# Transformer block with token mixing, quantized causal attention and top-two experts

A Trainium2 kernel in raw Bass, and a series of changes to it. Each change is traced through the code, then its result is given.

The kernel takes 4096 tokens as 32 tiles of 128, grouped into eight groups of four. Each engine runs its own queue, and a software pipeline gives iteration `it` of TensorE work from groups `it` down to `it - 3`: first mix, quantization and projections, scores, attention output, then second mix and routing. The helper `wait` turns a group number into a semaphore threshold, and buffers such as `kx`, `bd2` and `sc` alternate between two copies guarded by such waits. TensorE writes eight PSUM banks that several steps share, ScalarE and VectorE empty them, and GpSimd and DMA queues do the spreading and scattering. A second loop then runs 79 expert tiles over the routed rows, and a last step combines the two expert outputs of each token.

## The inputs

The reference program's inputs, by name, type and shape:

~~~text
x: float32 [128, 32, 256]
itok_B_0_7: int32 [128]
itok_B_1_198: int32 [128]
L0_cond_weights: float32 [8, 32, 32]
L0_attn_wq: float32 [256, 256]
L0_attn_wk: float32 [256, 256]
L0_attn_wv: float32 [256, 256]
L0_attn_wp: float32 [256, 256]
L0_cond2_weights: float32 [200, 32, 32]
L0_ffn_router_w: float32 [256, 16]
L0_ffn_gate_w: float32 [16, 256, 96]
L0_ffn_up_w: float32 [16, 256, 96]
L0_ffn_down_w: float32 [16, 96, 256]
~~~

## The kernel

This version passes the check below. Parts that the changes do not touch are left out, as marked.

~~~python
import concourse.bass as bass
from concourse import mybir
from contextlib import ExitStack
P = 128
BATCH, SEQ, D = 128, 32, 256
TOKENS = BATCH * SEQ
TILES = TOKENS // P
TG = 4
GROUPS = TILES // TG
GT = TG * P
BT = P // SEQ
KC = D // P
H, HD = 16, 16
HC = P // HD
VW = HD + 1
SLOTS = 4
E, F, TOPK = 16, 96, 2
ROW = D + 2
PITCH = TOKENS + P
EXPERT_TILES = (TOKENS * TOPK + E * (P - 1)) // P
LOADED = 28
LAG = 3
DEEP = 8
TF = 2
FIN = TILES // TF
PADS = 16
EPS = 1e-5
AMAX_MIN = 1e-5 * EPS ** 0.5
MAGIC = 1.5 * 2.0 ** 23
QMAX = 127.0
NEG = -1e37
C_MIN = 1e-25
STAGES = 4
Y_ROWS = TOKENS * TOPK
# ... lines 35 to 38 left out
ALU = mybir.AluOpType
ACT = mybir.ActivationFunctionType
AX = mybir.AxisListType
def build(nc, x, sub, cond, w_mix1, wq, wk, wv, wp, w_mix2, w_router, w_gate, w_up, w_down, out):
    with ExitStack() as ctx:
        build_in(ctx, nc, x, sub, cond, w_mix1, wq, wk, wv, wp, w_mix2, w_router, w_gate, w_up, w_down, out)
def build_in(ctx, nc, x, sub, cond, w_mix1, wq, wk, wv, wp, w_mix2, w_router, w_gate, w_up, w_down, out):
    def sb(name, shape, dt=fp32):
        return ctx.enter_context(nc.sbuf_tensor(name, shape, dt))
    def sem(name):
        return ctx.enter_context(nc.semaphore(name))
    mix_d = [nc.dram_tensor(f"mix{i}_d", [BATCH, SEQ * SEQ], fp32, kind="Internal").ap() for i in range(2)]
    v_d = nc.dram_tensor("v_d", [GT, H * VW], fp32, kind="Internal").ap()
    routed = nc.dram_tensor("routed", [E * PITCH, ROW], fp32, kind="Internal").ap()
    y_d = nc.dram_tensor("y_d", [Y_ROWS, D], fp32, kind="Internal").ap()
    X = sb("X", [P, TILES, D])
    arena = sb("arena", [P, 2 * KC * HC * GT])
    KX_WORDS = KC * HC * GT
    kx = [arena[:, i * KX_WORDS:(i + 1) * KX_WORDS].rearrange("p (c h t) -> p c h t", c=KC, h=HC) for i in range(2)]
    vx = sb("vx", [P, TG * BT, SLOTS, SLOTS * VW])
    ids = sb("ids", [P, 2], i32)
    bd1 = [sb(f"bd1_{i}", [P, TG, BT, SEQ]) for i in range(2)]
    bd2 = [sb(f"bd2_{i}", [P, TG, BT, SEQ]) for i in range(2)]
    w_nat = X[:, 16:24, :].rearrange("p (w o) d -> p w o d", w=4)
    w_z = X[:, 24:32, :].rearrange("p (w o) d -> p w o d", w=4)
    w_q = X[:, 12:16, :].rearrange("p t d -> p (t d)").bitcast(bf16).rearrange("p (w o d) -> p w o d", w=4, o=KC)
    wT = sb("wT", [P, 4, KC, D], bf16)
    wabs = sb("wabs", [P, 4])
    am = sb("am", [P, 4])
    am_eps = sb("am_eps", [P, 4])
    am_inv = sb("am_inv", [P, 4])
    c_qk = sb("c_qk", [P, 2])
    rw = sb("rw", [P, KC, E])
    ident = sb("ident", [P, P])
    ident_b = sb("ident_b", [P, P], bf16)
    ones = sb("ones", [P, P])
    ones_b = sb("ones_b", [P, P], bf16)
    before = sb("before", [P, P], bf16)
    warm = sb("warm", [P, 1])
    causal = sb("causal", [P, SEQ])
    causal_b = sb("causal_b", [P, SEQ], bf16)
    seen = sb("seen", [P, BT, SEQ])
    own = sb("own", [P, BT])
    half = sb("half", [P, 2, TG])
# ... lines 83 to 123 left out
    GU_WORDS, DW_WORDS, PAD_WORDS = KC * E * 2 * F, E * D, PADS * ROW
    gu = arena[:, 0:GU_WORDS].rearrange("p (c e f) -> p c e f", c=KC, e=E)
    dw = arena[0:F, GU_WORDS:GU_WORDS + DW_WORDS].rearrange("p (e d) -> p e d", e=E)
    PAD_AT = GU_WORDS + DW_WORDS
    pad = arena[:, PAD_AT:PAD_AT + PAD_WORDS].rearrange("p (k r) -> p k r", r=ROW)
    FIN_WORDS = TF * TOPK * D
    fin = [arena[:, i * FIN_WORDS:(i + 1) * FIN_WORDS].rearrange("p (t k d) -> p t k d", t=TF, k=TOPK) for i in range(FIN)]
    xe = [hrow[:, 0, i // TOPK, i % TOPK, :] for i in range(DEEP)]
    xeT = [qT[0][:, i, 0:D].rearrange("p (c t) -> p c t", c=KC) for i in range(2)]
    sg = [kT[:, 0, i * F:(i + 1) * F] for i in range(2)]
    hh = [kT[:, 1, i * F:(i + 1) * F] for i in range(2)]
    hhT = [sc[i][:, :, :].rearrange("p h j -> p (h j)")[0:F, 0:P] for i in range(2)]
    ye = [cen[:, i // TG, i % TG, :] for i in range(DEEP)]
    di = sb("di", [P, DEEP], i32)
# ... lines 138 to 140 left out
    pad_i = sb("pad_i", [P, 1], i32)
    sel = sb("sel", [P, E])
    cnt = sb("cnt", [P, E])
    cum = [sb(f"cum{i}", [P, E // 2 + E]) for i in range(2)]
    tile_no = sb("tile_no", [P, EXPERT_TILES])
    live = sb("live", [P, EXPERT_TILES])
    kp = sb("kp", [P, EXPERT_TILES])
    past = arena[:, PAD_AT + PAD_WORDS:PAD_AT + PAD_WORDS + EXPERT_TILES * E].rearrange("p (k e) -> p k e", e=E)
    skip = vx[:, :, :, :].rearrange("p n s r -> p (n s r)")[:, 0:EXPERT_TILES * E].rearrange("p (k e) -> p k e", e=E)
    ek = sb("ek", [P, EXPERT_TILES])
    first_row = sb("first_row", [P, EXPERT_TILES], i32)
    expert_of = sb("expert_of", [P, EXPERT_TILES + DEEP], i32)
    bank = [ctx.enter_context(nc.psum_tensor(f"bank{i}", [P, 512], fp32)) for i in range(8)]
    ps_a, ps_q, ps_k, ps_pt, ps_o, ps_c = bank[0], bank[1], bank[2], bank[5], bank[6], bank[7]
    ps_s = [bank[3], bank[4]]
    ps_h = [ps_c, ps_a]
    ids_in, w_in, rw_in = sem("ids_in"), sem("w_in"), sem("rw_in")
    mix_got, mix_put, bd1_in, bd2_in = [[sem(f"{n}{i}") for i in range(m)] for n, m in (("mix_got", 2), ("mix_put", 3), ("bd1_in", 2), ("bd2_in", 2))]
    x_in = [sem("x_in0"), sem("x_in1")]
    const_ok, bdz_ok, vxz_ok, zero0_ok, zero1_ok = [sem(n) for n in ("const_ok", "bdz_ok", "vxz_ok", "zero0_ok", "zero1_ok")]
    wabs_ok, am_sum, am_ok, wT_ps, wT_ok = [sem(n) for n in ("wabs_ok", "am_sum", "am_ok", "wT_ps", "wT_ok")]
    causal_ok = sem("causal_ok")
    y_ready, var_ok, rstd_ok, centred, s1_ok, z1_ok = [sem(n) for n in ("y_ready", "var_ok", "rstd_ok", "centred", "s1_ok", "z1_ok")]
    o_var_ok, o_rstd_ok, o_centred, mul_ok, sp_ok, z2_ok = [sem(n) for n in ("o_var_ok", "o_rstd_ok", "o_centred", "mul_ok", "sp_ok", "z2_ok")]
    xqT_ready, xqT_copied, srow_ready, srow_copied = [sem(n) for n in ("xqT_ready", "xqT_copied", "srow_ready", "srow_copied")]
    q_ready, q_copied, k_ready, k_scaled, v_ready, v_copied = [sem(n) for n in ("q_ready", "q_copied", "k_ready", "k_scaled", "v_ready", "v_copied")]
    kx_in, v_put, vx_in = sem("kx_in"), sem("v_put"), sem("vx_in")
    sc_ready, sc_copied, mx_ok, sub_ok, exp_ok = [sem(n) for n in ("sc_ready", "sc_copied", "mx_ok", "sub_ok", "exp_ok")]
    pT_ready, pT_copied, o_ready, o_ok = [sem(n) for n in ("pT_ready", "pT_copied", "o_ready", "o_ok")]
    oqT_ready, oqT_copied, proj_ready, x1_ok, h_ready, h_copied = [sem(n) for n in ("oqT_ready", "oqT_copied", "proj_ready", "x1_ok", "h_ready", "h_copied")]
    hT_ready, hT_copied, rt_ready, second_ok, rt_read, ratio_ok, both_ok, meta_ok, rank_ready, rank_used, pos_ok = [
        sem(n) for n in ("hT_ready", "hT_copied", "rt_ready", "second_ok", "rt_read", "ratio_ok", "both_ok", "meta_ok", "rank_ready", "rank_used", "pos_ok")]
# ... lines 173 to 182 left out
    def wait(eng, s, g, per_group, nth, lag=0):
        if isinstance(g, int) and g < lag:
            return
        eng.wait_ge(s, (g - lag) * per_group + nth)
    def absent(g):
        return not 0 <= g < GROUPS
    def stand(eng):
        eng.sem_inc(passed, 1)
    def since(eng, s, k, ago, first=1):
        if isinstance(k, int) and k < ago:
            return
        eng.wait_ge(s, k - ago + first)
# ... lines 195 to 206 left out
    def put_before(eng, j, i, ago):
        turn = i - 1 if j < ago else i
        if not (isinstance(turn, int) and turn < 1):
            eng.wait_ge(y_put[(j - ago) % DEEP], 16 * turn)
    def registers(eng, name, n, i):
        turn = i if isinstance(i, int) else "n"
        return [eng.alloc_register(f"{name}{m}_{turn}") for m in range(n)]
# ... lines 214 to 218 left out
    with nc.Block() as block:
        @block.sync
        def _(sp):
            sp.dma_start(ids[:, 0:1], sub.unsqueeze(1)).then_inc(ids_in, 16)
            sp.dma_start(ids[:, 1:2], cond.unsqueeze(1)).then_inc(ids_in, 16)
            for i, w in enumerate((wq, wk, wv, wp)):
                sp.dma_start(w_nat[:, i], w.rearrange("(o p) d -> p o d", p=P)).then_inc(w_in, 16)
            def load_x(g):
                sp.dma_start(X[:, g * TG:(g + 1) * TG, :], x_v[:, g * TG:(g + 1) * TG, :]).then_inc(x_in[g % 2], 16)
            def load_bd(dst, i, g, done):
                rows = mix_d[i].rearrange("(t b) (c d) -> b c t d", b=BT, d=SEQ)
                for b in range(BT):
                    sp.dma_start(dst[b * SEQ:(b + 1) * SEQ, :, b, :], rows[b][:, g * TG:(g + 1) * TG, :]).then_inc(done, 16)
            def load_bd1(g):
                if absent(g):
                    return
                wait(sp, y_ready, g, 2, 2, lag=2)
                load_bd(bd1[g % 2], 0, g, bd1_in[g % 2])
            def load_bd2(g):
                if absent(g):
                    return
                if g == 0:
                    sp.wait_ge(mix_put[2], 16)
                    sp.wait_ge(bdz_ok, 2)
                wait(sp, hT_ready, g, 2, 2, lag=2)
                load_bd(bd2[g % 2], 1, g, bd2_in[g % 2])
            def next_x(g):
                if absent(g):
                    return
                if g == 3:
                    sp.wait_ge(wT_ps, 1)
                sp.wait_ge(x_in[g % 2], (g // 2) * 16)
                load_x(g)
            def put_mix(i, t0, t1, part):
                sp.dma_start(mix_d[i][t0 * BT:t1 * BT, :], mix_rows[i][t0 * BT:t1 * BT, :]).then_inc(mix_put[part], 16)
            load_x(0)
            sp.wait_ge(mix_got[0], 16)
            put_mix(0, 0, TG, 0)
# ... lines 257 to 263 left out
            sp.wait_ge(mix_got[1], 16)
            put_mix(1, 0, TILES, 2)
            sp.dma_start(rw[:, :, :], w_router.rearrange("(c p) e -> p c e", p=P)).then_inc(rw_in, 16)
            def spread_k(g):
                if absent(g):
                    return
                wait(sp, k_scaled, g, 2, 2)
                wait(sp, sc_ready, g, TG, TG, lag=2)
                if g < 2:
                    sp.wait_ge((zero0_ok, zero1_ok)[g], 1)
                for h in range(HC):
                    rows = slice(h * HD, (h + 1) * HD)
                    sp.dma_start(kx[g % 2][rows, :, h, :], kT[rows, :, :]).then_inc(kx_in, 16)
            def put_v(g):
                if absent(g):
                    return
                wait(sp, v_copied, g, 2, 2)
                wait(sp, vx_in, g, 16 * SLOTS, 16 * SLOTS, lag=1)
                sp.dma_start(v_rows, v_sb[:, :, :, :].rearrange("p t h r -> p t (h r)")).then_inc(v_put, 16)
            def spread_v(g):
                if absent(g):
                    return
                if g == 0:
                    sp.wait_ge(vxz_ok, 1)
                wait(sp, v_put, g, 16, 16)
                wait(sp, o_ready, g, TG, TG, lag=1)
                for s in range(SLOTS):
                    sp.dma_start(vx[s * SEQ:(s + 1) * SEQ, :, s, :], v_slots[s]).then_inc(vx_in, 16)
            def iteration(it):
                put_v(it - 1)
                spread_v(it - 1)
                load_bd1(it + 2)
                load_bd2(it - 1)
                next_x(it + 2)
                spread_k(it)
# ... lines 299 to 301 left out
            E_PIECE = E // 2
# ... lines 303 to 324 left out
            def load_rows(k, j, i, row):
                if isinstance(k, int) and k >= EXPERT_TILES:
                    return
                since(sp, hh_ok, k, DEEP)
                sp.dma_start(xe[j], routed[bass.ds(row[j], P), :]).then_inc(xe_in[j], 16)
# ... lines 330 to 336 left out
        def _(pool):
# ... lines 338 to 376 left out
            def zero_kx1():
                pool.wait_ge(z1_ok, 1)
                g_.memset(kx[1][:, :, :, :], 0.0).then_inc(zero1_ok, 1)
            def rstd_x(g):
                if absent(g):
                    return
                wait(pool, var_ok, g, 1, 1)
                g_.tensor_tensor(rstd[:, 0, :], veps[:, 0, :], half[:, 0, :], ALU.pow).then_inc(rstd_ok, 1)
            def rstd_o(g):
                if absent(g):
                    return
                wait(pool, o_var_ok, g, 1, 1)
                g_.tensor_tensor(rstd[:, 1, :], veps[:, 1, :], half[:, 1, :], ALU.pow).then_inc(o_rstd_ok, 1)
            def sub_max(g, t):
                if absent(g):
                    return
                wait(pool, mx_ok, g, TG, t + 1)
                g_.tensor_tensor(sc[t % 2][:, :, :], sc[t % 2][:, :, :], mx[t % 2][:, :].unsqueeze(2).to_broadcast([P, H, SEQ]),
                                 ALU.subtract).then_inc(sub_ok, 1)
# ... lines 396 to 404 left out
            def zero_pad():
                pool.wait_ge(sc_ready, TILES)
                g_.memset(pad[:, :, :], 0.0).then_inc(pad_ok, 1)
            def put_pad():
                pool.wait_ge(padi_ok, 1)
                g_.indirect_dma_start(routed, bass.IndirectOffsetOnAxis(ap=pad_i[:, 0:1], axis=0), pad.rearrange("p k r -> p (k r)"), None).then_inc(padded, 16)
# ... lines 411 to 433 left out
            def put_rows(k, j, i, _):
                if isinstance(k, int) and k < 3:
                    return
                since(pool, ye_copied, k, 3)
                stand(pool)
                n = (j - 3) % DEEP
                g_.indirect_dma_start(y_d, bass.IndirectOffsetOnAxis(ap=di[:, n:n + 1], axis=0), ye[n], None,
                                      bounds_check=Y_ROWS - 1, oob_is_err=False).then_inc(y_put[n], 16)
            tiles(pool, put_rows)
        @block.scalar
        def _(act):
            a_ = nc.scalar
            a_.memzero(kx[0][:, :, :, :]).then_inc(zero0_ok, 1)
            a_.memzero(vx[:, :, :, :]).then_inc(vxz_ok, 1)
            def copy_w():
                act.wait_ge(wT_ps, 1)
                for i in range(2):
                    a_.activation(wT[:, 2 * i:2 * i + 2, :, :], ps_s[i][:, :].bitcast(bf16).rearrange("p (w c o) -> p w c o", w=2, c=KC), ACT.Copy).then_inc(wT_ok, 1)
            def centre(g, n):
                if absent(g):
# ... lines 454 to 460 left out
            def centre_o(g):
                if absent(g):
                    return
                wait(act, o_var_ok, g, 1, 1)
                for t in range(TG):
                    last = a_.activation(cen[:, 1, t, :], cen[:, 1, t, :], ACT.Identity, bias=nmean[:, 1, t:t + 1])
                last.then_inc(o_centred, 1)
            def round_o(g):
                if absent(g):
                    return
                wait(act, mul_ok, g, 1, 1)
                for t in range(TG):
                    last = a_.activation(cen[:, 1, t, :], cen[:, 1, t, :], ACT.Copy, bias=MAGIC, scale=mul[:, 1, t:t + 1])
                last.then_inc(z2_ok, 1)
            def copy_x(g, c):
                if absent(g):
                    return
                wait(act, xqT_ready, g, 2, c + 1)
                wait(act, q_ready, g, 2, 2, lag=1)
                wait(act, v_ready, g, 2, 2, lag=1)
                a_.activation(xq[:, c, :], (ps_q, ps_k)[c][:, :], ACT.Copy, bias=-MAGIC).then_inc(xqT_copied, 1)
            def copy_o(g, c):
                if absent(g):
                    return
                wait(act, oqT_ready, g, 2, c + 1)
                wait(act, proj_ready, g, 2, 2, lag=1)
                a_.activation(oq[:, c, :], ps_h[c][:, :], ACT.Copy, bias=-MAGIC).then_inc(oqT_copied, 1)
            def copy_srow(g):
                if absent(g):
                    return
                wait(act, srow_ready, g, 1, 1)
                wait(act, k_scaled, g, 2, 2, lag=1)
                a_.activation(s_row[:, :], ps_a[:, :], ACT.Copy).then_inc(srow_copied, 1)
            def copy_q(g, cc):
                if absent(g):
                    return
                wait(act, q_ready, g, 2, cc + 1)
                wait(act, sc_ready, g, TG, TG, lag=2)
                if g < 2:
                    act.wait_ge(mix_put[g + 1], 16)
                a_.activation(qT[g % 2][:, cc, :], ps_q[:, :], ACT.Copy).then_inc(q_copied, 1)
            def copy_v(g, n):
                if absent(g):
                    return
                wait(act, v_ready, g, 2, n + 1)
                wait(act, s1_ok, g, 1, 1)
                wait(act, v_put, g, 16, 16, lag=1)
                src = (ps_q, ps_k)[n]
                for k in range(2):
                    t = 2 * n + k
                    last = a_.activation(v_sb[:, t, :, 0:HD], src[:, k * D:(k + 1) * D].rearrange("p (h r) -> p h r", h=H), ACT.Copy, scale=s_v[:, t:t + 1])
                last.then_inc(v_copied, 1)
            def copy_scores(g, t):
                if absent(g):
                    return
                wait(act, sc_ready, g, TG, t + 1)
                if t >= 2:
                    wait(act, exp_ok, g, TG, t - 1)
                else:
                    wait(act, exp_ok, g, TG, TG + t - 1, lag=1)
                a_.activation(sc[t % 2][:, :, :].rearrange("p h j -> p (h j)"), ps_s[t % 2][:, :], ACT.Copy).then_inc(sc_copied, 1)
            def exp_(g, t):
                if absent(g):
                    return
                wait(act, sub_ok, g, TG, t + 1)
                wait(act, s1_ok, g, 1, 1)
                if t >= 2:
                    wait(act, pT_ready, g, TG, t - 1)
                else:
                    wait(act, pT_ready, g, TG, TG + t - 1, lag=1)
                a_.activation(pr[t % 2][:, :, :, :].rearrange("p c s j -> p s c j"),
                              sc[t % 2][:, :, :].rearrange("p (s c) j -> p s c j", c=SLOTS), ACT.Exp, scale=s_qk[g % 2][:, t:t + 1]).then_inc(exp_ok, 1)
            def copy_pT(g, t):
                if absent(g):
                    return
                wait(act, pT_ready, g, TG, t + 1)
                if t >= 2:
                    wait(act, o_ready, g, TG, t - 1)
                else:
                    wait(act, o_ready, g, TG, TG + t - 1, lag=1)
                a_.activation(pT[t % 2][:, :, :], ps_pt[:, :].rearrange("p (c i) -> p c i", c=SLOTS), ACT.Copy).then_inc(pT_copied, 1)
            def copy_h(g, n):
                if absent(g):
                    return
                wait(act, h_ready, g, 2, n + 1)
                if g >= 2:
                    act.wait_ge(scattered[g % 2], 16 * TG * TOPK * (g // 2))
                for k in range(TOPK):
                    last = a_.activation(hrow[:, g % 2, 2 * n:2 * n + 2, k, 0:D], ps_a[:, :].rearrange("p (t d) -> p t d", t=2), ACT.Copy)
                last.then_inc(h_copied, 1)
            def copy_hT(g, n):
                if absent(g):
                    return
                wait(act, hT_ready, g, 2, n + 1)
                wait(act, rt_ready, g, 1, 1, lag=1)
                wait(act, h_ready, g, 2, 2, lag=1)
                a_.activation(hT[:, :, 2 * n * P:(2 * n + 2) * P], ps_h[n][:, :].rearrange("p (c t) -> p c t", c=KC), ACT.Copy).then_inc(hT_copied, 1)
            def exp_router(g):
                if absent(g):
                    return
                wait(act, second_ok, g, 1, 1)
                a_.activation(ratio[:, :], second[:, :], ACT.Exp).then_inc(ratio_ok, 1)
            def iteration(it):
                copy_pT(it - 2, 2)
                exp_(it - 2, 3)
                copy_hT(it - 3, 0)
                copy_pT(it - 2, 3)
                copy_hT(it - 3, 1)
                centre(it, 0)
                centre(it, 1)
                if it == 0:
                    copy_w()
                copy_h(it - 3, 0)
                copy_scores(it - 1, 0)
                centre_o(it - 2)
                copy_scores(it - 1, 1)
                copy_h(it - 3, 1)
                copy_x(it, 0)
                copy_x(it, 1)
                exp_(it - 1, 0)
                copy_srow(it)
                exp_router(it - 3)
                copy_v(it, 0)
                copy_scores(it - 1, 2)
                copy_pT(it - 1, 0)
                round_o(it - 2)
                exp_(it - 1, 1)
                copy_q(it, 0)
                copy_o(it - 2, 0)
                copy_o(it - 2, 1)
                copy_scores(it - 1, 3)
                copy_pT(it - 1, 1)
                exp_(it - 1, 2)
                copy_q(it, 1)
                copy_v(it, 1)
            for it in range(GROUPS + STAGES):
                iteration(it)
            act.wait_ge(const_ok, 1)
            a_.activation(warm[:, :], warm[:, :], ACT.Silu)
            def step(k, j, i, _):
                if not (isinstance(k, int) and k >= EXPERT_TILES):
                    since(act, xeT_ready, k, 0)
                    since(act, gu_ready, k, 2)
                    a_.activation(xeT[j % 2], bank[j % 2][:, 0:D].rearrange("p (c t) -> p c t", c=KC), ACT.Copy).then_inc(xeT_copied, 1)
                if not (isinstance(k, int) and not 1 <= k <= EXPERT_TILES):
                    n = (j + 1) % 2
                    since(act, gu_ready, k, 1)
                    since(act, hh_ok, k, 3)
                    a_.activation(sg[n], bank[2 + n][:, 0:F], ACT.Silu).then_inc(silu_ok, 1)
                if not (isinstance(k, int) and k < 3):
                    n = (j - 3) % DEEP
                    since(act, ye_ready, k, 3)
                    put_before(act, j, i, 3)
                    a_.activation(ye[n], bank[6 + n % 2][:, 0:D], ACT.Copy).then_inc(ye_copied, 1)
            tiles(act, step)
            for q in range(FIN):
# ... lines 617 to 619 left out
        def _(dve):
            v = nc.vector
            dve.wait_ge(w_in, 64)
            v.tensor_reduce(wabs[:, :], w_nat[:, :, :, :], AX.XY, ALU.add, apply_absolute_value=True).then_inc(wabs_ok, 1)
            dve.wait_ge(am_sum, 1)
            v.tensor_scalar(am[:, :], bank[0][:, 0:4], 1.0 / (D * D), None, ALU.mult)
# ... lines 626 to 640 left out
            dve.drain()
            v.tensor_scalar(causal_b[:, :], causal[:, :], 1.0, -NEG, ALU.subtract, ALU.mult).then_inc(causal_ok, 1)
            def stats1(g, n):
                if absent(g):
                    return
                wait(dve, y_ready, g, 2, n + 1)
                for t in (2 * n, 2 * n + 1):
                    v.bn_stats(stats[:, 0, t, :], (ps_q, ps_k)[n][:, (t % 2) * D:(t % 2 + 1) * D])
            def moments(g, i, done):
                dve.drain()
                for t in range(TG):
                    v.bn_aggr(mv[:, i, t, :], stats[:, i, t, :])
                dve.drain()
                v.tensor_scalar(nmean[:, i, :], mv[:, i, :, 0], -1.0, None, ALU.mult)
                v.tensor_scalar(veps[:, i, :], mv[:, i, :, 1], EPS, None, ALU.add).then_inc(done, 1)
            def moments_x(g):
                if not absent(g):
                    moments(g, 0, var_ok)
            def moments_o(g):
                if not absent(g):
                    moments(g, 1, o_var_ok)
# ... lines 662 to 670 left out
            def step_x(g):
# ... lines 672 to 679 left out
                v.tensor_scalar(s_qk[g % 2][:, :], s1, c_qk[:, 0:1], HD ** -0.5, ALU.mult, ALU.mult)
                v.tensor_scalar(s_v[:, :], s1, am[:, 2:3], None, ALU.mult).then_inc(s1_ok, 1)
            def round_x(g):
                if absent(g):
                    return
                dve.drain()
                for t in range(TG):
                    last = v.tensor_scalar(cen[:, 0, t, :], cen[:, 0, t, :], mul[:, 0, t:t + 1], MAGIC, ALU.mult, ALU.add)
                last.then_inc(z1_ok, 1)
            def largest_o(g):
                if absent(g):
                    return
                wait(dve, o_centred, g, 1, 1)
                v.tensor_reduce(amax[:, 1, :], cen[:, 1, :, :], AX.X, ALU.max, apply_absolute_value=True)
            def factor_o(g):
                if absent(g):
                    return
                dve.drain()
                v.tensor_scalar(amax[:, 1, :], amax[:, 1, :], AMAX_MIN, 1.0 / QMAX, ALU.max, ALU.mult)
                dve.drain()
                v.reciprocal(mul[:, 1, :], amax[:, 1, :]).then_inc(mul_ok, 1)
            def step_o(g):
                if absent(g):
                    return
                wait(dve, o_rstd_ok, g, 1, 1)
                dve.drain()
                v.tensor_tensor(step_of[:, 1, :], amax[:, 1, :], rstd[:, 1, :], ALU.mult)
                dve.drain()
                v.tensor_scalar(s_p[:, :], step_of[:, 1, :], am[:, 3:4], None, ALU.mult)
            def scale_k(g, cc):
                if absent(g):
                    return
                wait(dve, k_ready, g, 2, cc + 1)
                wait(dve, srow_copied, g, 1, 1)
                wait(dve, kx_in, g, 16 * HC, 16 * HC, lag=1)
                v.tensor_tensor(kT[:, cc, :], ps_k[:, :], s_row[:, :], ALU.mult).then_inc(k_scaled, 1)
            def row_max(g, t):
                if absent(g):
                    return
                wait(dve, sc_copied, g, TG, t + 1)
                if t >= 2:
                    wait(dve, sub_ok, g, TG, t - 1)
                else:
                    wait(dve, sub_ok, g, TG, TG + t - 1, lag=1)
                v.tensor_reduce(mx[t % 2][:, :], sc[t % 2][:, :, :], AX.X, ALU.max).then_inc(mx_ok, 1)
            def norm_o(g, t):
                if absent(g):
# ... lines 727 to 735 left out
            def stats_o(g, t):
                if absent(g):
                    return
                dve.drain()
                v.bn_stats(stats[:, 1, t, :], o_sb[:, t, :])
# ... lines 741 to 750 left out
            def rivals(g):
                if absent(g):
                    return
                wait(dve, rt_ready, g, 1, 1)
                for t in range(TG):
                    v.max(top[:, t, :], ps_c[:, t * E:(t + 1) * E])
                dve.drain()
                v.tensor_tensor(second[:, :], top[:, :, 1], top[:, :, 0], ALU.subtract).then_inc(second_ok, 1)
# ... lines 759 to 782 left out
            def place(g):
# ... lines 784 to 788 left out
                dve.drain()
                v.tensor_tensor(filled[:, :], filled[:, :], ps_a[:, TG * E:(TG + 1) * E], ALU.add).then_inc(rank_used, 1)
                v.tensor_tensor(posh[:, :, :, :], hot[:, :, :, :], pos[:, :, :].unsqueeze(2).to_broadcast([P, TG, TOPK, E]), ALU.mult)
                dve.drain()
# ... lines 793 to 874 left out
            def step(k, j, i, _):
# ... lines 876 to 882 left out
                if not (isinstance(k, int) and not 2 <= k <= EXPERT_TILES + 1):
                    n = j % 2
                    since(dve, hhT_ready, k, 2)
                    since(dve, ye_ready, k, 4)
                    v.tensor_copy(hhT[n], bank[4 + n][0:F, 0:P]).then_inc(hhT_copied, 1)
            tiles(dve, step)
            for q in range(FIN):
# ... lines 890 to 895 left out
        def _(pe):
            t_ = nc.tensor
            pe.wait_ge(wabs_ok, 1)
            pe.wait_ge(const_ok, 1)
            t_.matmul(bank[0][:, 0:4], ones[:, :], wabs[:, :], start=True, stop=True).then_inc(am_sum, 1)
            def transpose_w():
                pe.wait_ge(am_ok, 1)
                for i in range(4):
                    ps = ps_s[i // 2][:, :].bitcast(bf16).rearrange("p (w c o) -> p w c o", w=2, c=KC)
                    for c in range(KC):
                        for o in range(KC):
                            last = t_.transpose(ps[:, i % 2, c, o * P:(o + 1) * P], w_q[:, i, o, c * P:(c + 1) * P], ident_b[:, :])
                last.then_inc(wT_ps, 1)
# ... lines 909 to 922 left out
            def transpose_x(g, c):
                if absent(g):
                    return
                wait(pe, z1_ok, g, 1, 1)
                for t in range(TG):
                    last = t_.transpose((ps_q, ps_k)[c][:, t * P:(t + 1) * P], cen[:, 0, t, c * P:(c + 1) * P], ident[:, :])
                last.then_inc(xqT_ready, 1)
            def transpose_o(g, c):
# ... lines 931 to 937 left out
                else:
                    wait(pe, rank_used, g, 1, 1, lag=1)
                for t in range(TG):
                    last = t_.transpose(ps_h[c][:, t * P:(t + 1) * P], cen[:, 1, t, c * P:(c + 1) * P], ident[:, :])
                last.then_inc(oqT_ready, 1)
            def spread_s(g):
                if absent(g):
                    return
                wait(pe, s1_ok, g, 1, 1)
                wait(pe, srow_copied, g, 1, 1, lag=1)
                wait(pe, h_copied, g, 2, 2, lag=3)
                for t in range(TG):
                    last = t_.transpose(ps_a[:, t * P:(t + 1) * P], s1[:, t:t + 1].to_broadcast([P, P]), ident[:, :])
                last.then_inc(srow_ready, 1)
            def project_T(w, cc, ps, done):
                for c in range(KC):
                    last = t_.matmul(ps[:, :], wT[:, w, c, cc * P:(cc + 1) * P], xq[:, c, :], start=(c == 0), stop=(c == KC - 1))
                last.then_inc(done, 1)
            def project_q(g, cc):
                if absent(g):
                    return
                wait(pe, xqT_copied, g, 2, 2)
                if cc == 0:
                    wait(pe, v_copied, g, 2, 1)
                else:
                    wait(pe, q_copied, g, 2, 1)
                project_T(0, cc, ps_q, q_ready)
            def project_k(g, cc):
                if absent(g):
                    return
                wait(pe, xqT_copied, g, 2, 2)
                if cc == 1:
                    wait(pe, k_scaled, g, 2, 1)
                project_T(1, cc, ps_k, k_ready)
            def project_v(g, n):
                if absent(g):
                    return
                if g == 0:
                    pe.wait_ge(wT_ok, 2)
                wait(pe, xqT_copied, g, 2, 2)
                if n == 1:
                    wait(pe, k_scaled, g, 2, 2)
                for k in range(2):
                    t = 2 * n + k
                    for c in range(KC):
                        last = t_.matmul((ps_q, ps_k)[n][:, k * D:(k + 1) * D], xq[:, c, t * P:(t + 1) * P], wT[:, 2, c, :], start=(c == 0), stop=(c == KC - 1))
                last.then_inc(v_ready, 1)
            def scores(g, t):
                if absent(g):
                    return
                if t == 0:
                    wait(pe, kx_in, g, 16 * HC, 16 * HC)
                    wait(pe, q_copied, g, 2, 2)
                    if g == 0:
                        pe.wait_ge(causal_ok, 1)
                if t >= 2:
                    wait(pe, sc_copied, g, TG, t - 1)
                else:
                    wait(pe, sc_copied, g, TG, TG + t - 1, lag=1)
                t_.matmul(ps_s[t % 2][:, :], ident_b[:, :], causal_b[:, :].unsqueeze(1).to_broadcast([P, H, SEQ]), start=True, stop=False, skip_group_check=True)
                for c in range(KC):
                    for b in range(BT):
                        cols = slice(t * P + b * SEQ, t * P + (b + 1) * SEQ)
                        last = t_.matmul(ps_s[t % 2][b * SEQ:(b + 1) * SEQ, c * HC * SEQ:(c + 1) * HC * SEQ], qT[g % 2][:, c, cols], kx[g % 2][:, c, :, cols],
                                         start=False, stop=True, skip_group_check=True)
                last.then_inc(sc_ready, 1)
            def transpose_p(g, t):
                if absent(g):
                    return
                wait(pe, exp_ok, g, TG, t + 1)
                if t > 0:
                    wait(pe, pT_copied, g, TG, t)
                else:
                    wait(pe, pT_copied, g, TG, TG, lag=1)
                for c in range(SLOTS):
                    last = t_.transpose(ps_pt[:, c * P:(c + 1) * P], pr[t % 2][:, c, :, :].rearrange("p s j -> p (s j)"), ident[:, :])
                last.then_inc(pT_ready, 1)
            def attend(g, t):
                if absent(g):
                    return
                wait(pe, pT_copied, g, TG, t + 1)
                if t == 0:
                    wait(pe, vx_in, g, 16 * SLOTS, 16 * SLOTS)
                    wait(pe, o_ok, g, TG, TG, lag=1)
                else:
                    wait(pe, o_ok, g, TG, t)
                o = ps_o[:, 0:H * VW].rearrange("p (s c r) -> p s c r", s=SLOTS, c=SLOTS)
                for c in range(SLOTS):
                    for b in range(BT):
                        last = t_.matmul(o[b * SEQ:(b + 1) * SEQ, :, c, :], pT[t % 2][:, c, b * SEQ:(b + 1) * SEQ],
                                         vx[:, t * BT + b, :, c * VW:(c + 1) * VW], start=True, stop=True)
                last.then_inc(o_ready, 1)
            def project_o(g, n):
                if absent(g):
                    return
                wait(pe, oqT_copied, g, 2, 2)
                for k in range(2):
                    t = 2 * n + k
                    for c in range(KC):
                        last = t_.matmul(ps_h[n][:, k * D:(k + 1) * D], oq[:, c, t * P:(t + 1) * P], wT[:, 3, c, :], start=(c == 0), stop=(c == KC - 1))
                last.then_inc(proj_ready, 1)
            def rows_h(g, n):
                if absent(g):
                    return
                if n == 0:
                    wait(pe, hT_copied, g, 2, 2)
                else:
                    wait(pe, h_copied, g, 2, 1)
                for k in range(2):
                    t = 2 * n + k
                    for c in range(KC):
                        last = t_.transpose(ps_a[:, k * D + c * P:k * D + (c + 1) * P], hT[:, c, t * P:(t + 1) * P], ident[:, :])
                last.then_inc(h_ready, 1)
            def mix2_T(g, n):
                if absent(g):
                    return
                if n == 0:
                    pe.wait_ge(bd2_in[g % 2], 16 * BT * (g // 2 + 1))
                wait(pe, x1_ok, g, 2, n + 1)
                for k in range(2):
                    t = 2 * n + k
                    for c in range(KC):
                        last = t_.matmul(ps_h[n][:, (c * 2 + k) * P:(c * 2 + k + 1) * P],
                                         X[:, g * TG + t, c * P:(c + 1) * P],
                                         bd2[g % 2][:, t, :, :].rearrange("p b d -> p (b d)"), start=True, stop=True)
                last.then_inc(hT_ready, 1)
            def router(g):
                if absent(g):
                    return
                if g == 0:
                    pe.wait_ge(rw_in, 16)
                wait(pe, hT_copied, g, 2, 2)
                for t in range(TG):
                    for c in range(KC):
                        last = t_.matmul(ps_c[:, t * E:(t + 1) * E], hT[:, c, t * P:(t + 1) * P], rw[:, c, :], start=(c == 0), stop=(c == KC - 1))
                last.then_inc(rt_ready, 1)
            def rank(g):
# ... lines 1075 to 1081 left out
                for k in range(1, TG):
                    t_.matmul(ps_a[:, k * E:TG * E], ones_b[:, :], m[:, 0:(TG - k) * E], start=(k == 1), stop=False, skip_group_check=True)
                t_.matmul(ps_a[:, 0:TG * E], before[:, :], m, start=False, stop=True, skip_group_check=True)
                for k in range(TG):
                    last = t_.matmul(ps_a[:, TG * E:(TG + 1) * E], ones_b[:, :], m[:, k * E:(k + 1) * E], start=(k == 0), stop=(k == TG - 1), skip_group_check=True)
                last.then_inc(rank_ready, 1)
            def iteration(it):
                mix1(it, 0)
                mix2_T(it - 3, 0)
                mix1(it, 1)
                if it == 0:
                    transpose_w()
                attend(it - 2, 2)
                transpose_p(it - 2, 3)
                mix2_T(it - 3, 1)
                attend(it - 2, 3)
                rows_h(it - 3, 0)
                scores(it - 1, 0)
                router(it - 3)
                scores(it - 1, 1)
                rows_h(it - 3, 1)
                scores(it - 1, 2)
                transpose_x(it, 0)
                transpose_x(it, 1)
                spread_s(it)
                project_v(it, 0)
                project_k(it, 0)
                transpose_p(it - 1, 0)
                rank(it - 3)
                scores(it - 1, 3)
                project_q(it, 0)
                project_k(it, 1)
                attend(it - 1, 0)
                transpose_o(it - 2, 0)
                transpose_o(it - 2, 1)
                transpose_p(it - 1, 1)
                project_q(it, 1)
# ... lines 1119 to 1129 left out
            def experts_of(k):
                experts = expert_regs[:EXPERT_TILES + LAG - k]
                pe.load(experts, expert_of[0:1, k:k + len(experts)])
                return [pe.snap(r, min_val=0, max_val=E - 1) for r in experts]
            def step(k, expert):
# ... lines 1135 to 1148 left out
                if not (isinstance(k, int) and not 2 <= k <= EXPERT_TILES + 1):
                    n = j % 2
                    since(pe, hh_ok, k, 2)
                    since(pe, hhT_copied, k, 4)
                    t_.transpose(bank[4 + n][0:F, 0:P], hh[n], ident[:, :]).then_inc(hhT_ready, 1)
                if not (isinstance(k, int) and k < 3):
                    n = (j + 1) % 2
                    since(pe, hhT_copied, k, 3)
                    since(pe, ye_copied, k, 5)
                    t_.matmul(bank[6 + n][:, 0:D], hhT[n], dw[:, bass.ds(expert[m], 1), :].rearrange("p o d -> p (o d)"), start=True, stop=True).then_inc(ye_ready, 1)
            for k in range(EXPERT_TILES + LAG):
                if k % LOADED == 0:
                    experts = experts_of(k)
                step(k, experts)
_INS = ["x", "itok_B_0_7", "itok_B_1_198", "L0_cond_weights", "L0_attn_wq", "L0_attn_wk", "L0_attn_wv", "L0_attn_wp",
        "L0_cond2_weights", "L0_ffn_router_w", "L0_ffn_gate_w", "L0_ffn_up_w", "L0_ffn_down_w"]
def kernel(**inputs):
# ... lines 1166 to 1170 left out
    for name in _INS:
        a = _np.ascontiguousarray(inputs[name])
        arrays[f"in_{name}"] = a
        args.append(nc.dram_tensor(f"in_{name}", a.shape, mybir.dt.from_np(a.dtype), kind="ExternalInput").ap())
    args.append(nc.dram_tensor("out_x", (BATCH, SEQ, D), fp32, kind="ExternalOutput").ap())
# ... lines 1176 to 1179 left out
~~~

## The check

Each version is built for the chip and then run in the instruction-level simulator with its race detector on. The run must end, and the outputs must be finite and agree with the reference within bounds. A version can fail by a data race (a PSUM bank conflict among them), a semaphore race, a deadlock, NaN or inf, wrong values, a read of memory that it has not written, or a refusal by the build. The simulator fills memory that was never written with NaN and refuses most reads of bytes that still belong to an earlier tile.

## Change 1, to the kernel above

~~~diff
--- before.py
+++ after.py
@@ -553,7 +553,6 @@
                     return
                 wait(act, hT_ready, g, 2, n + 1)
                 wait(act, rt_ready, g, 1, 1, lag=1)
-                wait(act, h_ready, g, 2, 2, lag=1)
                 a_.activation(hT[:, :, 2 * n * P:(2 * n + 2) * P], ps_h[n][:, :].rearrange("p (c t) -> p c t", c=KC), ACT.Copy).then_inc(hT_copied, 1)
             def exp_router(g):
                 if absent(g):
@@ -947,7 +946,7 @@
                 wait(pe, srow_copied, g, 1, 1, lag=1)
                 wait(pe, h_copied, g, 2, 2, lag=3)
                 for t in range(TG):
-                    last = t_.transpose(ps_a[:, t * P:(t + 1) * P], s1[:, t:t + 1].to_broadcast([P, P]), ident[:, :])
+                    last = t_.matmul(ps_a[:, t * P:(t + 1) * P], s1[:, t:t + 1].to_broadcast([P, P]), ident[:, :], start=True, stop=True)
                 last.then_inc(srow_ready, 1)
             def project_T(w, cc, ps, done):
                 for c in range(KC):
~~~

The change removes copy_hT's wait on h_ready for the previous group, and makes spread_s fill ps_a with a start=True, stop=True matmul against ident in place of a transpose. Two things are to be checked: whether rows_h has finished reading hT for one group before copy_hT overwrites it for the next, and whether the matmul leaves s1 laid along the columns of ps_a as the transpose did.

`rows_h(it - 3, 1)` stands in PE iteration `it`, and the next group's `mix2_T` stands in iteration `it + 1`. `copy_hT` keeps `wait(act, hT_ready, g, 2, n + 1)`. For group 1 and n = 0 this asks for 3, and the third increment rides on the last matmul of `mix2_T(1, 0)`, issued after all transposes of `rows_h(0, 1)`. The Trainium skill, page "TensorE: Matmul & The Clock Gate", states that matmuls complete in program order and that a transpose is a matmul in transpose mode. The count therefore proves the old `hT` read, for every group.

In `spread_s` the stationary operand has s1[k, t] in every column of row k. Against `ident`, output element (m, n) is s1[n, t], so all 128 rows carry `s1` along columns `t * P:(t + 1) * P`. A transpose is the same product, in.T @ identity. The four blocks of 128 columns fill the 512-column bank. Each `start=True` clears written-bits and leaves the other blocks' data, and nothing accumulates. `copy_srow` waits for `srow_ready` on the last matmul and reads all four blocks.

Verdict: it passes the check.

Result: the version passed the check.

## Change 2, to the kernel above

~~~diff
--- before.py
+++ after.py
@@ -553,7 +553,6 @@
                     return
                 wait(act, hT_ready, g, 2, n + 1)
                 wait(act, rt_ready, g, 1, 1, lag=1)
-                wait(act, h_ready, g, 2, 2, lag=1)
                 a_.activation(hT[:, :, 2 * n * P:(2 * n + 2) * P], ps_h[n][:, :].rearrange("p (c t) -> p c t", c=KC), ACT.Copy).then_inc(hT_copied, 1)
             def exp_router(g):
                 if absent(g):
~~~

The change removes from copy_hT the wait on h_ready for the previous group and leaves everything else as it was. Two things are to be checked: whether the remaining waits and the program order of the engines keep copy_hT from writing hT before rows_h of the previous group has read it, and whether router's reads of hT for that group are also complete by then.

`hT_ready` rises twice per group, so `copy_hT(g, 0)` waits for 2g + 1. That increment is attached to the last matmul of `mix2_T(g, 0)`, which PE issues in iteration g + 3. `rows_h(g - 1, 0)` and `rows_h(g - 1, 1)` were issued in iteration g + 2, ahead of it on the same queue. PE matmuls start and end in program order, transposes included, so 2g + 1 is reached only after all eight transposes that read `hT` for group g - 1. `copy_hT(g, 1)` waits for 2g + 2 and follows on ACT. The removed threshold, h_ready at 2g, was already implied.

`router(g - 1)` issues eight matmuls that read `hT`, and its last one raises `rt_ready` once per group. `wait(act, rt_ready, g, 1, 1, lag=1)` still asks for g, the count reached when group g - 1 has been routed. In the other direction, `rows_h(g, 0)` and `router(g)` wait for `hT_copied` at 2g + 2. Both readers thus finish before the overwrite and start after the new contents are complete.

Verdict: it passes the check.

Result: the version passed the check.

## Change 3, on top of change 1

~~~diff
--- before.py
+++ after.py
@@ -241,6 +241,7 @@
                     sp.wait_ge(mix_put[2], 16)
                     sp.wait_ge(bdz_ok, 2)
                 wait(sp, hT_ready, g, 2, 2, lag=2)
+                wait(sp, h_ready, g, 2, 2, lag=2)
                 load_bd(bd2[g % 2], 1, g, bd2_in[g % 2])
             def next_x(g):
                 if absent(g):
@@ -1035,7 +1036,7 @@
                     for c in range(KC):
                         last = t_.matmul(ps_h[n][:, k * D:(k + 1) * D], oq[:, c, t * P:(t + 1) * P], wT[:, 3, c, :], start=(c == 0), stop=(c == KC - 1))
                 last.then_inc(proj_ready, 1)
-            def rows_h(g, n):
+            def mix2(g, n):
                 if absent(g):
                     return
                 if n == 0:
@@ -1044,8 +1045,8 @@
                     wait(pe, h_copied, g, 2, 1)
                 for k in range(2):
                     t = 2 * n + k
-                    for c in range(KC):
-                        last = t_.transpose(ps_a[:, k * D + c * P:k * D + (c + 1) * P], hT[:, c, t * P:(t + 1) * P], ident[:, :])
+                    last = t_.matmul(ps_a[:, k * D:(k + 1) * D], bd2[g % 2][:, t, :, :].rearrange("p b d -> p (b d)"),
+                                     X[:, g * TG + t, :], start=True, stop=True)
                 last.then_inc(h_ready, 1)
             def mix2_T(g, n):
                 if absent(g):
@@ -1094,11 +1095,11 @@
                 transpose_p(it - 2, 3)
                 mix2_T(it - 3, 1)
                 attend(it - 2, 3)
-                rows_h(it - 3, 0)
+                mix2(it - 3, 0)
                 scores(it - 1, 0)
                 router(it - 3)
                 scores(it - 1, 1)
-                rows_h(it - 3, 1)
+                mix2(it - 3, 1)
                 scores(it - 1, 2)
                 transpose_x(it, 0)
                 transpose_x(it, 1)
~~~

The change replaces rows_h, which transposed hT into ps_a, by mix2, which multiplies bd2 with X directly, and adds an h_ready wait to load_bd2. Two things are to be checked: whether the added wait keeps load_bd2 from refilling a bd2 buffer that mix2 still reads without closing a cycle of waits, and whether mix2 yields the token rows that copy_h expects in ps_a.

`bd2[g % 2]` was last used by group g - 2. `mix2_T(g - 2, 1)` raises `hT_ready` to 2(g - 2) + 2 and `mix2(g - 2, 1)` raises `h_ready` to the same number. `load_bd2(g)` waits for both, so its DMAs are issued after every read. SP calls `load_bd2(it - 1)` in iteration `it` and so waits for `mix2(it - 3, 1)` of PE iteration `it`. Besides what SP loads ahead of its loop, such as `rw`, the PE steps ahead of that need, of SP's loads, `X` and `bd1` for group it, `bd2_in` for it - 3, `vx_in` for it - 2 and `kx_in` for it - 1. SP issued these in iterations it - 2, it - 2, it - 1 and it - 1, so nothing SP does later is needed and no circle closes.

`mix2_T` forms X.T @ bd2 with channels on partitions. `mix2` swaps the operands and forms bd2.T @ X, tokens on partitions and 256 channels in columns. The two k blocks fill columns 0:256 and 256:512, the `(t d)` order of `copy_h`. The second `start=True` clears bits, not the first block's data. `x1_ok` and `bd2_in` were waited for in `mix2_T` earlier on PE, and `hT_copied` frees `ps_a`.

Verdict: it passes the check.

Result: the version passed the check.

## Change 4, on top of change 3

~~~diff
--- before.py
+++ after.py
@@ -947,7 +947,7 @@
                 wait(pe, srow_copied, g, 1, 1, lag=1)
                 wait(pe, h_copied, g, 2, 2, lag=3)
                 for t in range(TG):
-                    last = t_.matmul(ps_a[:, t * P:(t + 1) * P], s1[:, t:t + 1].to_broadcast([P, P]), ident[:, :], start=True, stop=True)
+                    last = t_.transpose(ps_a[:, t * P:(t + 1) * P], s1[:, t:t + 1].to_broadcast([P, P]), ident[:, :])
                 last.then_inc(srow_ready, 1)
             def project_T(w, cc, ps, done):
                 for c in range(KC):
~~~

The change makes spread_s fill ps_a with transposes of the broadcast s1 columns in place of matmuls against ident. Two things are to be checked: whether the transposes put the same values in the same columns of ps_a for copy_srow, and whether the written-bits they leave in that bank are cleared by a later start=True before rank's start=False matmuls accumulate there.

The input of transpose t is column t of `s1` repeated 128 times, so element (k, m) is s1[k, t]. The output element (m, n) is input element (n, m), which is s1[n, t] in every row m. Block t lands in columns `t * P:(t + 1) * P`, and the four blocks fill the 512 columns `copy_srow` copies after `srow_ready`. The columns of `ps_k` are the same tokens in the same order, so `scale_k` multiplies each by its own step.

The Trainium skill, page "PSUM — Partial Sum Buffer", states that an fp32 transpose sets written-bits and that a starting matmul clears them over its whole bank in the quadrants written. After `spread_s`, the loop in `rank` opens with k = 1 and `start=(k == 1)`, writing all 128 partitions and so clearing the whole bank. It sets columns 16:64, and k = 2 and 3 add there. The `before` matmul adds on 16:64 and overwrites 0:16, whose bits are clear. The totals in 64:80 start again with `start=(k == 0)`. No bit from `spread_s` survives to turn an overwrite into an add.

Verdict: it passes the check.

Result: the version passed the check.

## Change 5, on top of change 3

~~~diff
--- before.py
+++ after.py
@@ -12,6 +12,8 @@
 KC = D // P
 H, HD = 16, 16
 HC = P // HD
+HR = HC // 2
+HALF = KC * HR * SEQ
 VW = HD + 1
 SLOTS = 4
 E, F, TOPK = 16, 96, 2
@@ -53,8 +55,8 @@
     y_d = nc.dram_tensor("y_d", [Y_ROWS, D], fp32, kind="Internal").ap()
     X = sb("X", [P, TILES, D])
     arena = sb("arena", [P, 2 * KC * HC * GT])
-    KX_WORDS = KC * HC * GT
-    kx = [arena[:, i * KX_WORDS:(i + 1) * KX_WORDS].rearrange("p (c h t) -> p c h t", c=KC, h=HC) for i in range(2)]
+    KX_WORDS = KC * HR * GT
+    kx = [arena[:, 2 * i * KX_WORDS:(2 * i + 1) * KX_WORDS].rearrange("p (c h t) -> p c h t", c=KC, h=HR) for i in range(2)]
     vx = sb("vx", [P, TG * BT, SLOTS, SLOTS * VW])
     ids = sb("ids", [P, 2], i32)
     bd1 = [sb(f"bd1_{i}", [P, TG, BT, SEQ]) for i in range(2)]
@@ -150,7 +152,10 @@
     ek = sb("ek", [P, EXPERT_TILES])
     first_row = sb("first_row", [P, EXPERT_TILES], i32)
     expert_of = sb("expert_of", [P, EXPERT_TILES + DEEP], i32)
-    bank = [ctx.enter_context(nc.psum_tensor(f"bank{i}", [P, 512], fp32)) for i in range(8)]
+    bank = [ctx.enter_context(nc.psum_tensor(f"bank{i}", [P, 512], fp32)) for i in range(3)]
+    pair = ctx.enter_context(nc.psum_tensor("pair", [P, 2, 512], fp32))
+    bank += [pair[:, 0, :], pair[:, 1, :]]
+    bank += [ctx.enter_context(nc.psum_tensor(f"bank{i}", [P, 512], fp32)) for i in range(5, 8)]
     ps_a, ps_q, ps_k, ps_pt, ps_o, ps_c = bank[0], bank[1], bank[2], bank[5], bank[6], bank[7]
     ps_s = [bank[3], bank[4]]
     ps_h = [ps_c, ps_a]
@@ -274,7 +279,7 @@
                     sp.wait_ge((zero0_ok, zero1_ok)[g], 1)
                 for h in range(HC):
                     rows = slice(h * HD, (h + 1) * HD)
-                    sp.dma_start(kx[g % 2][rows, :, h, :], kT[rows, :, :]).then_inc(kx_in, 16)
+                    sp.dma_start(kx[g % 2][rows, :, h % HR, :], kT[rows, :, :]).then_inc(kx_in, 16)
             def put_v(g):
                 if absent(g):
                     return
@@ -554,6 +559,7 @@
                     return
                 wait(act, hT_ready, g, 2, n + 1)
                 wait(act, rt_ready, g, 1, 1, lag=1)
+                wait(act, h_ready, g, 2, 2, lag=1)
                 a_.activation(hT[:, :, 2 * n * P:(2 * n + 2) * P], ps_h[n][:, :].rearrange("p (c t) -> p c t", c=KC), ACT.Copy).then_inc(hT_copied, 1)
             def exp_router(g):
                 if absent(g):
@@ -572,16 +578,16 @@
                     copy_w()
                 copy_h(it - 3, 0)
                 copy_scores(it - 1, 0)
+                copy_scores(it - 1, 1)
                 centre_o(it - 2)
-                copy_scores(it - 1, 1)
                 copy_h(it - 3, 1)
                 copy_x(it, 0)
                 copy_x(it, 1)
                 exp_(it - 1, 0)
                 copy_srow(it)
                 exp_router(it - 3)
+                copy_scores(it - 1, 2)
                 copy_v(it, 0)
-                copy_scores(it - 1, 2)
                 copy_pT(it - 1, 0)
                 round_o(it - 2)
                 exp_(it - 1, 1)
@@ -990,16 +996,19 @@
                     wait(pe, q_copied, g, 2, 2)
                     if g == 0:
                         pe.wait_ge(causal_ok, 1)
-                if t >= 2:
-                    wait(pe, sc_copied, g, TG, t - 1)
+                if t >= 1:
+                    wait(pe, sc_copied, g, TG, t)
                 else:
-                    wait(pe, sc_copied, g, TG, TG + t - 1, lag=1)
-                t_.matmul(ps_s[t % 2][:, :], ident_b[:, :], causal_b[:, :].unsqueeze(1).to_broadcast([P, H, SEQ]), start=True, stop=False, skip_group_check=True)
+                    wait(pe, sc_copied, g, TG, TG, lag=1)
+                for r in range(2):
+                    t_.matmul(ps_s[r][:, 0:HALF], ident_b[:, :], causal_b[:, :].unsqueeze(1).to_broadcast([P, H // 2, SEQ]), start=True, stop=False, skip_group_check=True)
                 for c in range(KC):
                     for b in range(BT):
                         cols = slice(t * P + b * SEQ, t * P + (b + 1) * SEQ)
-                        last = t_.matmul(ps_s[t % 2][b * SEQ:(b + 1) * SEQ, c * HC * SEQ:(c + 1) * HC * SEQ], qT[g % 2][:, c, cols], kx[g % 2][:, c, :, cols],
-                                         start=False, stop=True, skip_group_check=True)
+                        for r in range(2):
+                            rows = slice(r * P // 2, (r + 1) * P // 2)
+                            last = t_.matmul(ps_s[r][b * SEQ:(b + 1) * SEQ, c * HR * SEQ:(c + 1) * HR * SEQ], qT[g % 2][rows, c, cols], kx[g % 2][rows, c, :, cols],
+                                             start=False, stop=True, skip_group_check=True)
                 last.then_inc(sc_ready, 1)
             def transpose_p(g, t):
                 if absent(g):
@@ -1100,9 +1109,9 @@
                 router(it - 3)
                 scores(it - 1, 1)
                 mix2(it - 3, 1)
-                scores(it - 1, 2)
                 transpose_x(it, 0)
                 transpose_x(it, 1)
+                scores(it - 1, 2)
                 spread_s(it)
                 project_v(it, 0)
                 project_k(it, 0)
~~~

The change halves kx, splits each scores tile by row halves over both ps_s banks, reorders score steps, and restores copy_hT's h_ready wait. Two things are to be checked: whether the bank and columns copy_scores reads hold all 16 heads of tile t in sc's order, and whether the sc_copied waits protect both banks without deadlock in the new order.

HR is 4 and HALF is 2 * 4 * 32 = 256. For every tile `scores` writes columns 0:256 of both banks: `ps_s[0]` receives heads 0–3 and 8–11 from rows 0–63, `ps_s[1]` heads 4–7 and 12–15 from rows 64–127. `copy_scores` still reads `ps_s[t % 2][:, :]`, all 512 columns of one bank, into 16 head slots of 32 columns. For even t, slots 0–3 are right, slots 4–7 hold heads 8–11, and slots 8–15 come from columns 256:512. `scores` no longer writes those columns; `transpose_w` filled them with weight bits. For odd t, slots 0–7 hold heads 4–7 and 12–15. Half of the heads of each tile are never copied, and unmasked leftovers enter the softmax.

The waits hold. `scores(g, t)` asks for 4g + t copies, or 4g at t = 0, so the preceding tile is copied before either bank is rewritten. ACT's `copy_scores(it - 1, 1)` precedes `copy_x`, and PE's `transpose_x` precedes `scores(it - 1, 2)`. `copy_scores(it - 1, 2)` comes after `copy_srow(it)`, and `spread_s(it)` stands ahead of `scores(it - 1, 3)`, so no circle arises. The run ends with attention computed from wrong scores.

Verdict: it gives wrong values.

Result: the version gave wrong values.

~~~text
output 0 (128, 32, 256): relative error 5.977e-01 (under 2e-2 is asked for); farthest at (65, 3, 51): -1006.84521484375 for 1880.8531494140625
~~~

## Change 6, on top of change 3

~~~diff
--- before.py
+++ after.py
@@ -12,6 +12,8 @@
 KC = D // P
 H, HD = 16, 16
 HC = P // HD
+HR = HC // 2
+HALF = KC * HR * SEQ
 VW = HD + 1
 SLOTS = 4
 E, F, TOPK = 16, 96, 2
@@ -53,8 +55,8 @@
     y_d = nc.dram_tensor("y_d", [Y_ROWS, D], fp32, kind="Internal").ap()
     X = sb("X", [P, TILES, D])
     arena = sb("arena", [P, 2 * KC * HC * GT])
-    KX_WORDS = KC * HC * GT
-    kx = [arena[:, i * KX_WORDS:(i + 1) * KX_WORDS].rearrange("p (c h t) -> p c h t", c=KC, h=HC) for i in range(2)]
+    KX_WORDS = KC * HR * GT
+    kx = [arena[:, 2 * i * KX_WORDS:(2 * i + 1) * KX_WORDS].rearrange("p (c h t) -> p c h t", c=KC, h=HR) for i in range(2)]
     vx = sb("vx", [P, TG * BT, SLOTS, SLOTS * VW])
     ids = sb("ids", [P, 2], i32)
     bd1 = [sb(f"bd1_{i}", [P, TG, BT, SEQ]) for i in range(2)]
@@ -150,7 +152,10 @@
     ek = sb("ek", [P, EXPERT_TILES])
     first_row = sb("first_row", [P, EXPERT_TILES], i32)
     expert_of = sb("expert_of", [P, EXPERT_TILES + DEEP], i32)
-    bank = [ctx.enter_context(nc.psum_tensor(f"bank{i}", [P, 512], fp32)) for i in range(8)]
+    bank = [ctx.enter_context(nc.psum_tensor(f"bank{i}", [P, 512], fp32)) for i in range(3)]
+    pair = ctx.enter_context(nc.psum_tensor("pair", [P, 2, 512], fp32))
+    bank += [pair[:, 0, :], pair[:, 1, :]]
+    bank += [ctx.enter_context(nc.psum_tensor(f"bank{i}", [P, 512], fp32)) for i in range(5, 8)]
     ps_a, ps_q, ps_k, ps_pt, ps_o, ps_c = bank[0], bank[1], bank[2], bank[5], bank[6], bank[7]
     ps_s = [bank[3], bank[4]]
     ps_h = [ps_c, ps_a]
@@ -274,7 +279,7 @@
                     sp.wait_ge((zero0_ok, zero1_ok)[g], 1)
                 for h in range(HC):
                     rows = slice(h * HD, (h + 1) * HD)
-                    sp.dma_start(kx[g % 2][rows, :, h, :], kT[rows, :, :]).then_inc(kx_in, 16)
+                    sp.dma_start(kx[g % 2][rows, :, h % HR, :], kT[rows, :, :]).then_inc(kx_in, 16)
             def put_v(g):
                 if absent(g):
                     return
@@ -572,16 +577,16 @@
                     copy_w()
                 copy_h(it - 3, 0)
                 copy_scores(it - 1, 0)
+                copy_scores(it - 1, 1)
                 centre_o(it - 2)
-                copy_scores(it - 1, 1)
                 copy_h(it - 3, 1)
                 copy_x(it, 0)
                 copy_x(it, 1)
                 exp_(it - 1, 0)
                 copy_srow(it)
                 exp_router(it - 3)
+                copy_scores(it - 1, 2)
                 copy_v(it, 0)
-                copy_scores(it - 1, 2)
                 copy_pT(it - 1, 0)
                 round_o(it - 2)
                 exp_(it - 1, 1)
@@ -990,16 +995,19 @@
                     wait(pe, q_copied, g, 2, 2)
                     if g == 0:
                         pe.wait_ge(causal_ok, 1)
-                if t >= 2:
-                    wait(pe, sc_copied, g, TG, t - 1)
+                if t >= 1:
+                    wait(pe, sc_copied, g, TG, t)
                 else:
-                    wait(pe, sc_copied, g, TG, TG + t - 1, lag=1)
-                t_.matmul(ps_s[t % 2][:, :], ident_b[:, :], causal_b[:, :].unsqueeze(1).to_broadcast([P, H, SEQ]), start=True, stop=False, skip_group_check=True)
+                    wait(pe, sc_copied, g, TG, TG, lag=1)
+                for r in range(2):
+                    t_.matmul(ps_s[r][:, 0:HALF], ident_b[:, :], causal_b[:, :].unsqueeze(1).to_broadcast([P, H // 2, SEQ]), start=True, stop=False, skip_group_check=True)
                 for c in range(KC):
                     for b in range(BT):
                         cols = slice(t * P + b * SEQ, t * P + (b + 1) * SEQ)
-                        last = t_.matmul(ps_s[t % 2][b * SEQ:(b + 1) * SEQ, c * HC * SEQ:(c + 1) * HC * SEQ], qT[g % 2][:, c, cols], kx[g % 2][:, c, :, cols],
-                                         start=False, stop=True, skip_group_check=True)
+                        for r in range(2):
+                            rows = slice(r * P // 2, (r + 1) * P // 2)
+                            last = t_.matmul(ps_s[r][b * SEQ:(b + 1) * SEQ, c * HR * SEQ:(c + 1) * HR * SEQ], qT[g % 2][rows, c, cols], kx[g % 2][rows, c, :, cols],
+                                             start=False, stop=True, skip_group_check=True)
                 last.then_inc(sc_ready, 1)
             def transpose_p(g, t):
                 if absent(g):
@@ -1100,9 +1108,9 @@
                 router(it - 3)
                 scores(it - 1, 1)
                 mix2(it - 3, 1)
-                scores(it - 1, 2)
                 transpose_x(it, 0)
                 transpose_x(it, 1)
+                scores(it - 1, 2)
                 spread_s(it)
                 project_v(it, 0)
                 project_k(it, 0)
~~~

The change halves kx, computes each scores tile as two 64-row contractions into the first HALF columns of both ps_s banks, and reorders score steps. Two things are to be checked: whether the sc_copied waits keep scores from overwriting either bank before it is copied, without deadlock, and whether copy_scores delivers to sc every head of tile t from where scores put it.

`scores(g, t)` waits for `sc_copied` at 4g + t when t is 1 or more, and at 4(g - 1) + 4 when t is 0. Every earlier tile is then copied, so neither bank is overwritten early. PE's `scores(it - 1, 2)` needs `copy_scores(it - 1, 1)`, which ACT reaches ahead of `copy_x(it, 0)`. `copy_x` needs `transpose_x`, now ahead of `scores(it - 1, 2)`. `copy_scores(it - 1, 2)` follows `copy_srow(it)`, whose `spread_s(it)` comes after `scores(it - 1, 2)` and before `scores(it - 1, 3)`. No circle closes.

With HALF = 2 * 4 * 32 = 256, head 8c + 4r + k of a tile lies in bank r at column 32(4c + k). `copy_scores` still has `ps_s[t % 2][:, :]` as its source: one bank, 512 columns, 16 slots. An even tile takes heads 0–3 and 8–11 into slots 0–7, an odd tile heads 4–7 and 12–15. Slots 8–15 take columns 256:512, which `scores` leaves untouched and `transpose_w` filled with weight bits, so the read is of written memory. The tile's other eight heads, in the other bank, are never copied, and `exp_` works on misplaced and foreign scores.

Verdict: it gives wrong values.

Result: the version gave wrong values.

~~~text
output 0 (128, 32, 256): relative error 5.977e-01 (under 2e-2 is asked for); farthest at (65, 3, 51): -1006.84521484375 for 1880.852294921875
~~~
